# A change to a kernel

A Trainium2 kernel in raw Bass. Each change is traced through the code before it is run; then its result is given, and at the end why.

## The inputs

The reference program's inputs, by name, type and shape:

~~~text
x: float32 [4, 512, 256]
ctx_1024: float32 [4, 512, 256]
L0_xattn_Wq: float32 [256, 256]
L0_xattn_bq: float32 [256]
L0_xattn_Wk: float32 [256, 256]
L0_xattn_bk: float32 [256]
L0_xattn_Wv: float32 [256, 256]
L0_xattn_bv: float32 [256]
L0_xattn_Wo: float32 [256, 256]
L0_xattn_bo: float32 [256]
L0_ffn_gate_w: float32 [8, 256]
L0_ffn_gate_b: float32 [8]
L0_ffn_w0: float32 [8, 512, 256]
L0_ffn_b0: float32 [8, 512]
L0_ffn_w1: float32 [8, 512, 256]
L0_ffn_b1: float32 [8, 512]
L0_ffn_w2: float32 [8, 256, 512]
L0_ffn_b2: float32 [8, 256]
~~~

## The kernel

This version passes the check below. Parts that the changes do not touch are left out, as marked.

~~~python
from contextlib import ExitStack
import concourse.bass as bass
from concourse import mybir
P = 128
ALU = mybir.AluOpType
ACT = mybir.ActivationFunctionType
F32 = mybir.dt.float32
F32R = mybir.dt.float32r
BF16 = mybir.dt.bfloat16
I32 = mybir.dt.int32
U32 = mybir.dt.uint32
AX_X = mybir.AxisListType.X
B, L, D = 4, 512, 256
H, HD = 16, 16
E, FH = 8, 512
TOPK = 3
HALF = L // 2
DT = D // P
TILES = B * L // P
TPB = L // P
NPAIR = B * H
EPS = 1e-5
KINDS = 4
BLOCKS = (2 * B * L + E * (P - 1)) // P
RING = 3
BLOCKS_PAD = BLOCKS + 2
ROW = D + E
# ... lines 28 to 31 left out
PAD = -3.0e38
# ... lines 33 to 36 left out
C_IND = C_ID + P
C_TRI = C_IND + 16
# ... lines 39 to 45 left out
def build(nc, x, ctx_in, wqkvo, bqk, bvo, gate_w, gate_b, w_01, w_2, b_ffn, tabs, const, out):
    with ExitStack() as ctx:
        def sem(name):
            return ctx.enter_context(nc.semaphore(name))
        KB16 = TILES * D * 4
        AT_WH, AT_WL, AT_W2 = 0, E * W01 * 4, 2 * E * W01 * 4
        AT_C, AT_F = AT_WH + E * W01 * 2, AT_WH + E * W01 * 2 + KB16
        AT_D, AT_E = AT_WL + E * W01 * 2, AT_WL + E * W01 * 2 + KB16
        AT_XS, AT_G = AT_W2, AT_W2 + KB16
        AT_B = AT_W2 + E * W2 * 4
        AT_TABS = AT_B + TILES * ROW * 4
        AT_WATT = AT_TABS + C_TABS * 4
        AT_RT = AT_WATT + 4 * DT * D * 4
# ... lines 59 to 62 left out
        def at(name, offset, shape, dt=F32):
            return nc.alloc_sbuf_tensor_at(name, shape, dt, offset=base + offset)
        small_at = [AT_SMALL]
        def small(name, shape, dt=F32):
            t = at(name, small_at[0], shape, dt)
            n = 4
            for m in shape[1:]:
                n *= m
            small_at[0] += (n + 31) // 32 * 32
            return t
# ... lines 73 to 80 left out
        head_sum = cst[:, C_IND:C_TRI]
        before = cst[:, C_TRI:C_ONE]
# ... lines 83 to 89 left out
        wq, wk, wv, wo = (w_att[:, n] for n in range(4))
# ... lines 91 to 93 left out
        v_bias = at("v_bias", AT_RT, [1, D])
# ... lines 95 to 99 left out
        xs = at("xs", AT_XS, [P, TILES, D])
        buf_b = at("buf_b", AT_B, [P, TILES * ROW])
        buf_c = at("buf_c", AT_C, [P, TILES * D])
        buf_d = at("buf_d", AT_D, [P, TILES * D])
        buf_e = at("buf_e", AT_E, [P, TILES * D])
        buf_f = at("buf_f", AT_F, [P, TILES * D])
        buf_g = at("buf_g", AT_G, [P, TILES * D])
        HALF_E = DT * FH
        EARLY = 4
        raw_a = [at(f"raw_a{n}", AT_G + n * HALF_E * 4, [P, HALF_E])[:, :] for n in range(4)]
        raw_b = [at(f"raw_b{n}", AT_WATT + n * HALF_E * 4, [P, HALF_E])[:, :] for n in range(2)]
        xn = buf_b[:, 0:TILES * D].rearrange("p (t d) -> p t d", d=D)
        v_spec = buf_b[:, 0:B * KINDS * D].rearrange("p (b k j) -> p b k j", b=B, k=KINDS)
        xn2 = buf_b[:, :].rearrange("p (t r) -> p t r", r=ROW)
        cs = buf_c[:, :].rearrange("p (t d) -> p t d", d=D)
        x_spec = buf_c[:, :].rearrange("p (c b f) -> p c b f", c=DT, b=B)
        uv_x = buf_d[:, :].rearrange("p (b o c d) -> p b o c d", b=B, o=2, c=2)
        q_spec = [buf_d[:, n * 2048:n * 2048 + 1024].rearrange("p (c f) -> p c f", c=DT) for n in range(2)]
        k_spec = [buf_d[:, n * 2048 + 1024:n * 2048 + 2048].rearrange("p (c f) -> p c f", c=DT) for n in range(2)]
        y_tmp = [buf_d[:, n * 512:n * 512 + 512] for n in range(4)]
# ... lines 120 to 129 stand in the diff
        c_eo = buf_e[0:NPAIR, 2 * W_:2 * W_ + L]
        c_exp = buf_e[0:NPAIR, 3 * W_:3 * W_ + L]
        c_mask = buf_e[0:NPAIR, 4 * W_:4 * W_ + L]
        c_w = buf_e[0:NPAIR, 5 * W_:5 * W_ + L]
        w_uv = buf_e[0:NPAIR, 6 * W_:6 * W_ + L]
        top8 = small("top8", [P, 8])
        top3 = small("top3", [P, 8])
        t_neg = small("t_neg", [P, 4])
# ... lines 138 to 145 stand in the diff
        r8 = small("r8", [P, 6, E])
        nbt = small("nbt", [P, E * TILES])
        slot_f = small("slot_f", [P, 2 * TILES])
        slot_i = small("slot_i", [P, 3, 2 * TILES], I32)
        slot_b = small("slot_b", [P, 2, 2 * TILES])
        pos_hot = buf_g[:, 0:2 * TILES * P // 2].bitcast(BF16).rearrange("p (n s) -> p n s", s=P)
        blk_hot = buf_g[:, TILES * P:TILES * P + 2 * TILES * 3 * BLOCKS // 2].bitcast(BF16).rearrange(
            "p (n v s) -> p n v s", v=3, s=BLOCKS)
        eb_t = buf_g[:, 0:BLOCKS_PAD * E]
        eb = small("eb", [P, BLOCKS_PAD])
        eb_i = small("eb_i", [P, BLOCKS_PAD], I32)
        e_hot = small("e_hot", [P, BLOCKS_PAD])
        idx_f = small("idx_f", [P, 3, BLOCKS])
        idx = small("idx", [P, 2, BLOCKS_PAD], I32)
# ... lines 160 to 165 stand in the diff
        YB_AT = (RING + 1) * FH
        yb = [ring[:, YB_AT + n * D:YB_AT + (n + 1) * D] for n in range(RING)]
        XG_AT = YB_AT + RING * D
        xg = [ring[:, XG_AT + n * ROW:XG_AT + (n + 1) * ROW] for n in range(RING)]
        xt_hi = at("xt_hi", AT_TABS, [P, DT, P], F32R)
        xt_lo = at("xt_lo", AT_TABS + D * 4, [P, DT, P], F32R)
        f_bias = at("f_bias", AT_TABS + 2 * D * 4, [P, BCOLS], F32R)
        bhot = [at(f"bhot{n}", AT_BHOT + n * P * 4, [P, P], F32R) for n in range(RING)]
        xn2_dram = nc.dram_tensor("xn2_dram", [B * L, ROW], F32).ap()
        out_rows = out.rearrange("b l d -> (b l) d")
        ps = [ctx.enter_context(nc.psum_tensor(f"ps{n}", [P, 512], F32)) for n in range(8)]
        s_cst, s_watt, s_small, s_fb = sem("s_cst"), sem("s_watt"), sem("s_small"), sem("s_fb")
        s_x = [sem(f"s_xin{b}") for b in range(B)]
        s_c = [sem(f"s_cin{b}") for b in range(B)]
        s_uvc, s_uvx = sem("s_uvc"), sem("s_uvx")
        s_xn, s_xbo = sem("s_xn"), sem("s_xbo")
        s_var, s_sd = sem("s_var"), sem("s_sd")
        s_fill, s_evac = sem("s_fill"), sem("s_evac")
        s_bias = sem("s_bias")
        s_prod, s_heads, s_pt = sem("s_prod"), sem("s_heads"), sem("s_pt")
        s_corr, s_ceo = sem("s_corr"), sem("s_ceo")
        s_neg, s_exp, s_wuv = sem("s_neg"), sem("s_exp"), sem("s_wuv")
        s_wtr, s_wt, s_wsp, s_wse, s_wtab = sem("s_wtr"), sem("s_wt"), sem("s_wsp"), sem("s_wse"), sem("s_wtab")
        s_yre, s_yim, s_vb = sem("s_yre"), sem("s_yim"), sem("s_vb")
        s_z, s_zc, s_zt, s_o, s_x1 = sem("s_z"), sem("s_zc"), sem("s_zt"), sem("s_o"), sem("s_x1")
        s_xn2, s_gt, s_gtc, s_lg = sem("s_xn2"), sem("s_gt"), sem("s_gtc"), sem("s_lg")
        s_m12, s_rexp, s_hot, s_rank = sem("s_m12"), sem("s_rexp"), sem("s_hot"), sem("s_rank")
        s_wcol, s_rowd, s_outd = sem("s_wcol"), sem("s_rowd"), sem("s_outd")
# ... lines 194 to 200 stand in the diff
        s_atp, s_atc, s_yp, s_yb = sem("s_atp"), sem("s_atc"), sem("s_yp"), sem("s_yb")
        s_sc = sem("s_sc")
        block = ctx.enter_context(nc.Block())
        def chain(eng, step):
            n = [0]
            def link(ins):
                n[0] += 1
# ... lines 208 to 215 stand in the diff
            xv = x.rearrange("b (a p) d -> b p a d", p=P)
            for b in range(B):
                sp.dma_start(cs[:, b * TPB:(b + 1) * TPB, :], cv[b]).then_inc(s_c[b], 16)
                sp.dma_start(xs[:, b * TPB:(b + 1) * TPB, :], xv[b]).then_inc(s_x[b], 16)
            for n in range(2 * EARLY):
                if n >= 4:
                    sp.wait_ge(s_lo, n - 3)
                sp.dma_start(raw_a[n % 4], w_01[n // 2][:, (n % 2) * HALF_E:(n % 2 + 1) * HALF_E]).then_inc(
                    s_raw[n % 4], 16)
            sp.wait_ge(s_lo, 2 * EARLY)
            sp.dma_start(bias_raw[0:E, :], b_ffn).then_inc(s_fb, 16)
            sp.dma_start(bias_raw[32:32 + E, :], b_ffn).then_inc(s_fb, 16)
            for n in range(2 * EARLY, 2 * E):
                m = n - 2 * EARLY
                if m == 0:
                    sp.wait_ge(s_o, TILES // 2)
                if m == 2:
                    ov = out.rearrange("b (a p) d -> b p a d", p=P)
                    for b in range(B):
                        sp.wait_ge(s_x1, 2 * (b + 1))
                        sp.dma_start(ov[b], xs[:, b * TPB:(b + 1) * TPB, :]).then_inc(s_outd, 16)
                if m >= 2:
                    sp.wait_ge(s_lo, n - 1)
                sp.dma_start(raw_b[m % 2], w_01[n // 2][:, (n % 2) * HALF_E:(n % 2 + 1) * HALF_E]).then_inc(
                    s_raw[4 + m % 2], 16)
            sp.wait_ge(s_wcol, 1)
            sp.dma_start(xn2_dram.rearrange("(t p) r -> p t r", p=P), xn2).then_inc(s_rowd, 16)
        @block.gpsimd
        def _(pool):
            link = chain(pool, p_step)
            def split_lo(n, raw):
                pool.wait_ge(s_hi, n + 1)
                c = slice(n * HALF_E, (n + 1) * HALF_E)
                nc.gpsimd.tensor_tensor(wl[:, c], raw[:, :], wh[:, c].bitcast(F32), ALU.subtract).then_inc(s_lo, 1)
            for b in range(B):
                pool.wait_ge(s_c[b], 16)
                lo, hi = cs[:, b * TPB:b * TPB + 2, :], cs[:, b * TPB + 2:b * TPB + 4, :]
                nc.gpsimd.tensor_tensor(uv_c[:, b, 0], lo, hi, ALU.add).then_inc(s_uvc, 1)
                nc.gpsimd.tensor_tensor(uv_c[:, b, 1], lo, hi, ALU.subtract).then_inc(s_uvc, 1)
            pool.wait_ge(s_small, 16 * 5)
            nc.gpsimd.tensor_scalar(qk_bias[:, :, :], qk_bias[:, :, :], float(L), None, ALU.mult).then_inc(s_bias, 1)
            nc.gpsimd.tensor_scalar(v_bias[:, :], v_bias[:, :], float(L), None, ALU.mult).then_inc(s_bias, 1)
            for n in range(2 * EARLY):
                split_lo(n, raw_a[n % 4])
# ... lines 260 to 268 stand in the diff
                wre2 = w_re2[:, :, b * H:(b + 1) * H].unsqueeze(3).broadcast_to([P, 2, H, HD])
                t3 = y_tmp[2].rearrange("p (o h e) -> p o h e", o=2, e=HD)
                t4 = y_tmp[3].rearrange("p (o h e) -> p o h e", o=2, e=HD)
                yim = y_spec[b % 2].rearrange("p (o r) (h e) -> p o r h e", o=2, e=HD)[:, :, 1]
                for o in range(2):
                    nc.gpsimd.tensor_tensor(t3[:, o], v[:, o, 0], wim[:, o], ALU.mult)
                    ins = nc.gpsimd.tensor_tensor(t4[:, o], v[:, o, 1], wre2[:, o], ALU.mult)
                link(ins)
                if b >= 2:
                    pool.wait_ge(s_z, DT * (b - 1))
# ... lines 279 to 286 stand in the diff
            def gather(i):
                nc.gpsimd.indirect_dma_start(
                    out=xg[i % RING], out_offset=None, in_=xn2_dram,
                    in_offset=bass.IndirectOffsetOnAxis(idx[:, 0, i:i + 1], axis=0)).then_inc(s_xg[i % RING], 16)
            pool.wait_ge(s_idx, 1)
# ... lines 292 to 299 stand in the diff
                nc.gpsimd.indirect_dma_start(
# ... lines 301 to 308 stand in the diff
            act.dma_start(tab[:, :], tabs).then_inc(s_cst, 16)
            act.dma_start(cst[:, :], const).then_inc(s_cst, 16)
            act.dma_start(w_att[:, :, :, :].rearrange("p n c j -> p n (c j)"),
                          wqkvo.rearrange("n p m -> p n m")).then_inc(s_watt, 16)
            act.dma_start(qk_bias[:, :, :].rearrange("p n c -> p (n c)"), bqk).then_inc(s_small, 16)
            act.dma_start(v_bias[:, :], bvo[0:1, :]).then_inc(s_small, 16)
            act.dma_start(o_bias[:, :], bvo[1:2, :].broadcast_to([P, D])).then_inc(s_small, 16)
            act.dma_start(gw[:, :, :], gate_w.rearrange("(c p) e -> p c e", p=P)).then_inc(s_small, 16)
            act.dma_start(gb[:, :], gate_b.broadcast_to([P, E])).then_inc(s_small, 16)
            def copy(o, i):
                return nc.scalar.activation(o, i, ACT.Copy)
            def split_hi(n, raw, ready, count):
                act.wait_ge(ready, count)
                copy(wh[:, n * HALF_E:(n + 1) * HALF_E], raw[:, :]).then_inc(s_hi, 1)
            def root(n):
                act.wait_ge(s_var, n + 1)
# ... lines 325 to 405 stand in the diff
            act.wait_ge(s_idxp, 1)
            act.dma_start(w2[:, E * W2 // 2:].rearrange("p (e w) -> p e w", w=W2),
                          w_2[E // 2:E].rearrange("e p w -> p e w")).then_inc(s_w2, 16)
            act.wait_ge(s_slot, 2)
            xt_out(0, 0)
# ... lines 411 to 422 left out
            with act.Fori(RING, BLOCKS - RING, RING) as i0:
                for n in range(RING):
                    step(i0 + n, n)
            for n in range(RING):
                step(BLOCKS - RING + n, n, ahead=RING - n)
        @block.vector
# ... lines 429 to 451 stand in the diff
                link(tt(ltmp[:, c], rstd[:, c], rstd[:, c], ALU.mult))
# ... lines 453 to 502 stand in the diff
            link(nc.vector.max(top8[0:NPAIR, :], corr[:, 0:L]))
            ts(t_neg[0:NPAIR, 0:1], top8[0:NPAIR, 0:1], -1.0, None, ALU.mult).then_inc(s_neg, 1)
            link(nc.vector.tensor_copy(top3[0:NPAIR, 0:TOPK], top8[0:NPAIR, 0:TOPK]))
            link(nc.vector.match_replace(rest, top3[0:NPAIR, :], corr, 3.0e38))
            tt(c_mask, rest[:, 0:L], corr[:, 0:L], ALU.not_equal)
            dve.wait_ge(s_exp, 2)
            link(nc.vector.tensor_reduce(t_exp[0:NPAIR, 3:4], t_exp[0:NPAIR, 0:TOPK], AX_X, ALU.add))
            link(nc.vector.reciprocal(t_neg[0:NPAIR, 1:2], t_exp[0:NPAIR, 3:4]))
            link(nc.vector.scalar_tensor_tensor(out=c_w, in0=c_mask, scalar=t_neg[0:NPAIR, 1:2], in1=c_exp,
# ... lines 512 to 517 stand in the diff
            link(nc.vector.tensor_copy(w_re2[0:1, 0, :], w_spec[0:1, 1, :]))
            nc.vector.memset(w_spec[0:1, 1, :], 0.0).then_inc(s_wtab, 1)
            dve.wait_ge(s_wtab, 1)
            dve.wait_ge(s_vb, 1)
            def y_re(b):
                v = v_spec[:, b].rearrange("p (o r) (h e) -> p o r h e", o=2, e=HD)
                w = w_spec[:, :, b * H:(b + 1) * H].rearrange("p (o r) h -> p o r h", o=2)
                t1 = y_tmp[0].rearrange("p (o h e) -> p o h e", o=2, e=HD)
                t2 = y_tmp[1].rearrange("p (o h e) -> p o h e", o=2, e=HD)
                yre = y_spec[b % 2].rearrange("p (o r) (h e) -> p o r h e", o=2, e=HD)[:, :, 0]
                for o in range(2):
                    wre = w[:, o, 0, :].unsqueeze(2).broadcast_to([P, H, HD])
                    wim = w[:, o, 1, :].unsqueeze(2).broadcast_to([P, H, HD])
                    tt(t1[:, o], v[:, o, 0], wre, ALU.mult)
                    ins = tt(t2[:, o], v[:, o, 1], wim, ALU.mult)
                link(ins)
                if b >= 2:
                    dve.wait_ge(s_z, DT * (b - 1))
                for o in range(2):
# ... lines 537 to 568 stand in the diff
            for r in (0, 32):
                ins = nc.vector.tensor_copy(bias_hi[r:r + E, :], bias_raw[r:r + E, :])
            link(ins)
            nc.vector.tensor_copy(f_bias[0:E, :], bias_hi[0:E, :])
            link(tt(f_bias[32:32 + E, :], bias_raw[32:32 + E, :], bias_hi[32:32 + E, :].bitcast(F32), ALU.subtract))
# ... lines 574 to 579 left out
            dve.wait_ge(s_lg, TILES // 2)
            link(tt(te(lg), te(ps[2][:, 0:TILES * E]), over_t(gb[:, :]), ALU.add))
            for src, mask, k in ((lg, m1, 0), (lg2, m2, 1)):
                link(nc.vector.tensor_reduce(r16[:, k, :], te(src), AX_X, ALU.max))
                link(tt(te(rtmp), te(src), over_e(r16[:, k, :]), ALU.is_equal))
                link(nc.vector.scalar_tensor_tensor(out=te(cand), in0=te(rtmp), scalar=-float(E),
                                                    in1=over_t(iota[:, 0:E]), op0=ALU.mult, op1=ALU.add))
# ... lines 587 to 591 left out
            tt(r16[:, 2, :], r16[:, 1, :], r16[:, 0, :], ALU.subtract).then_inc(s_m12, 1)
# ... lines 593 to 600 left out
            dve.wait_ge(s_xn2, B)
            tt(xn2[:, :, D:ROW], te(cum_a), te(cum_b), ALU.add).then_inc(s_wcol, 1)
# ... lines 603 to 607 left out
            src, dst = cum_a, cum_b
            sh = 1
            while sh < TILES:
# ... lines 611 to 613 left out
                src, dst = dst, src
# ... lines 615 to 635 left out
            nc.vector.tensor_copy(eb_i[:, :], eb[:, :]).then_inc(s_slot, 1)
            ts(e_hot[:, :], eb[:, :], bias_row, None, ALU.is_equal).then_inc(s_slot, 1)
# ... lines 638 to 668 left out
            nc.vector.tensor_copy(idx[:, 1, 0:BLOCKS], idx_f[:, 1, :]).then_inc(s_idx, 1)
            def bias_hot(i, n):
                ts(bhot[n][:, :], ones, e_hot[:, bass.ds(i, 1)], None, ALU.mult).then_inc(s_bh, 1)
            def xt_low(i):
                dve.wait_ge(s_xth, i + 1)
                tt(xt_lo[:, :, :].rearrange("p c t -> p (c t)"), ps[4][:, 0:D],
                   xt_hi[:, :, :].rearrange("p c t -> p (c t)").bitcast(F32), ALU.subtract).then_inc(s_xtc, 1)
            def gate(i, n):
                dve.wait_ge(s_sil, i + 1)
                dve.wait_ge(s_h0, i + 1)
                tt(sil[n], sil[n], ps[2][:, :], ALU.mult).then_inc(s_act, 1)
            def act_out(i, n):
                dve.wait_ge(s_atp, i + 1)
                nc.vector.tensor_copy(act_t.rearrange("p c t -> p (c t)"), ps[5][:, :]).then_inc(s_atc, 1)
# ... lines 683 to 700 left out
        def _(pe):
            mm = nc.tensor.matmul
            fills = [0]
            def fill_start():
                if fills[0] >= 4:
                    pe.wait_ge(s_evac, fills[0] - 3)
                bank = ps[fills[0] % 4]
                fills[0] += 1
                return bank
            def spectra(uv, ready):
                for b in range(B):
                    pe.wait_ge(ready, 2 * (b + 1))
                    for dt in range(DT):
                        bank = fill_start()
                        for o in range(2):
                            for c in range(2):
                                ins = mm(bank[:, o * 256:(o + 1) * 256], uv[:, b, o, c, dt * P:(dt + 1) * P],
                                         fwd[:, o, c, :], start=(c == 0), stop=(c == 1))
                        ins.then_inc(s_fill, 1)
            pe.wait_ge(s_cst, 32)
# ... lines 721 to 747 stand in the diff
                for w, spec in ((wk, c_spec), (wq, x_spec)):
                    for jt in range(DT):
                        bank = fill_start()
                        for dt in range(DT):
                            ins = mm(bank[:, :], w[:, dt, jt * P:(jt + 1) * P], spec[:, dt, b, :],
                                     start=(dt == 0), stop=(dt == DT - 1))
                        ins.then_inc(s_fill, 1)
                if b:
                    heads(b - 1)
            heads(B - 1)
            pe.wait_ge(s_pt, 1)
            for o in range(2):
                for r in range(2):
# ... lines 761 to 766 stand in the diff
                                          ident[0:NPAIR, 0:NPAIR])
            ins.then_inc(s_wtr, 1)
            pe.wait_ge(s_wt, 1)
            for k in range(KINDS):
                o, r = divmod(k, 2)
                for c in range(2):
                    ins = mm(ps[7][:, k * NPAIR:(k + 1) * NPAIR], fwd[:, o, c, r * P:(r + 1) * P],
                             w_t[:, 2 * o + c, :], start=(c == 0), stop=(c == 1))
            ins.then_inc(s_wsp, 1)
            def back(b):
                pe.wait_ge(s_yre, b + 1)
                pe.wait_ge(s_yim, b + 1)
                for jt in range(DT):
                    n = b * DT + jt
                    if n >= 4:
                        pe.wait_ge(s_zc, n - 3)
                    for o in range(2):
                        for r in range(2):
                            ins = mm(ps[n % 4][:, o * 256:(o + 1) * 256],
                                     y_spec[b % 2][:, 2 * o + r, jt * P:(jt + 1) * P], inv[:, 2 * o + r, :],
# ... lines 787 to 793 stand in the diff
                        pe.wait_ge(s_wse, 1)
                    if n >= 4:
                        pe.wait_ge(s_x1, n - 3)
                    for t in range(2):
                        for jt in range(DT):
                            at = (2 * m + t) * P
                            ins = mm(ps[4 + n % 4][:, t * 256:(t + 1) * 256], zt[:, jt, b, at:at + P], wo[:, jt, :],
                                     start=(jt == 0), stop=(jt == DT - 1))
                    ins.then_inc(s_o, 1)
# ... lines 803 to 807 left out
            def gate_rows(n):
                pe.wait_ge(s_gtc, n + 1)
                for t in range(2):
                    for c in range(DT):
                        ins = mm(ps[2][:, (2 * n + t) * E:(2 * n + t + 1) * E], gate_t[:, n % 2, t * DT + c, :],
                                 gw[:, c, :], start=(c == 0), stop=(c == DT - 1))
                ins.then_inc(s_lg, 1)
            pe.wait_ge(s_zc, DT * B)
            pe.wait_ge(s_small, 16 * 5)
            for n in range(TILES // 2):
                pe.wait_ge(s_xn2, n // 2 + 1)
                if n >= 2:
                    pe.wait_ge(s_gtc, n - 1)
# ... lines 821 to 824 left out
                ins.then_inc(s_gt, 1)
# ... lines 826 to 830 left out
            mm(ps[3][:, P:2 * P], ones, cand, start=True, stop=True).then_inc(s_rank, 1)
# ... lines 832 to 845 left out
            def hidden(half, n, bank, e, done):
# ... lines 847 to 852 left out
                ins.then_inc(done, 1)
# ... lines 854 to 858 left out
            def y_in(i, n, e):
                if not (isinstance(i, int) and i == 0):
                    pe.wait_ge(s_yb, i)
# ... lines 862 to 890 left out
            pe.wait_ge(s_lo, 2 * E)
# ... lines 892 to 897 left out
            pe.wait_ge(s_w2, 32)
# ... lines 899 to 966 left out
~~~

## The check

Each version is built for the chip and then run in the instruction-level simulator with its race detector on. The run must end, and the outputs must be finite and agree with the reference within bounds. A version can fail by a data race, a semaphore race, a deadlock, NaN or inf, wrong values, a read of memory that it has not written, or a refusal by the build. The simulator fills memory that was never written with NaN and refuses most reads of bytes that still belong to an earlier tile.

## Change 1, to the kernel above

~~~diff
--- before.py
+++ after.py
@@ -120,10 +120,11 @@
         c_spec = buf_e[:, :].rearrange("p (c b f) -> p c b f", c=DT, b=B)
         zt = buf_e[:, :].rearrange("p (c b t) -> p c b t", c=DT, b=B)
         uv_c = buf_f[:, :].rearrange("p (b o c d) -> p b o c d", b=B, o=2, c=2)
-        prod = [[buf_f[:, (n * 2 + m) * 1024:(n * 2 + m + 1) * 1024].rearrange("p (c f) -> p c f", c=DT)
-                 for m in range(2)] for n in range(2)]
+        same, cross = (buf_f[:, n * 1024:n * 1024 + 1024].rearrange("p (c f) -> p c f", c=DT) for n in range(2))
+        prod = [buf_f[:, 2048 + n * 1024:3072 + n * 1024].rearrange("p (c k f) -> p c k f", c=DT, k=KINDS)
+                for n in range(2)]
         y_spec = [buf_f[:, n * 1024:n * 1024 + 1024].rearrange("p (k j) -> p k j", k=KINDS) for n in range(2)]
-        z_tmp = [buf_c[:, n * 512:n * 512 + 512] for n in range(2)]
+        z_tmp = [buf_c[:, n * 512:n * 512 + 512] for n in range(4)]
         W_ = L + 8
         corr = buf_e[0:NPAIR, 0:W_]
         rest = buf_e[0:NPAIR, W_:2 * W_]
@@ -138,8 +139,10 @@
         t_exp = small("t_exp", [P, 4])
         nyq = small("nyq", [P, DT])
         stats = small("stats", [P, TILES, 6])
-        ln = small("ln", [P, 6, TILES])
-        mean, var, sd, rstd, nmr, ltmp = (ln[:, n] for n in range(6))
+        moments = small("moments", [P, TILES, 2])
+        ln = small("ln", [P, 5, TILES])
+        var, sd, rstd, nmr, ltmp = (ln[:, n] for n in range(5))
+        warm = small("warm", [P, 1])
         rt = at("rt", AT_RT, [P, 12, TILES * E])
         lg, lg2, m1, m2, cum_a, cum_b, tot, rank, rtmp, cand = (rt[:, n] for n in range(10))
         r16 = small("r16", [P, 8, TILES])
@@ -160,6 +163,7 @@
         gate_t = buf_g[:, 0:1024].rearrange("p (n c t) -> p n c t", n=2, c=DT * 2)
         bias_raw = buf_g[0:64, 1024:1024 + BCOLS]
         bias_hi = at("bias_hi", AT_G + 4 * (1024 + BCOLS), [64, BCOLS], F32R)
+        gate_w_of = [small(f"gate_w_of{n}", [P, 1]) for n in range(RING)]
         ring = at("ring", AT_B, [P, RING * (FH + D + ROW) + FH])
         sil = [ring[:, n * FH:(n + 1) * FH] for n in range(RING)]
         act_t = ring[:, RING * FH:(RING + 1) * FH].rearrange("p (c t) -> p c t", c=FH // P)
@@ -194,7 +198,8 @@
         s_slot, s_idxp, s_idx = sem("s_slot"), sem("s_idxp"), sem("s_idx")
         v_step, p_step = sem("v_step"), sem("p_step")
         s_raw = [sem(f"s_raw{n}") for n in range(6)]
-        s_hi, s_lo, s_w2, s_xth = sem("s_hi"), sem("s_lo"), sem("s_w2"), sem("s_xth")
+        s_hi, s_lo, s_w2, s_xth, s_gate = sem("s_hi"), sem("s_lo"), sem("s_w2"), sem("s_xth"), sem("s_gate")
+        s_rstd, s_warm, s_used, s_zt2 = sem("s_rstd"), sem("s_warm"), sem("s_used"), sem("s_zt2")
         s_xg = [sem(f"s_xg{n}") for n in range(RING)]
         s_xtp, s_xtc, s_bh = sem("s_xtp"), sem("s_xtc"), sem("s_bh")
         s_h1, s_h0, s_sil, s_act = sem("s_h1"), sem("s_h0"), sem("s_sil"), sem("s_act")
@@ -208,8 +213,8 @@
                 ins.then_inc(step, 1)
                 eng.wait_ge(step, n[0])
             return link
-        N_C, N_X, N_V = DT * B, 2 * DT * B, 2 * DT * B + 2 * B
-        FILLS = N_V + 2 * DT * B
+        N_C, N_X, N_QK = DT * B, 2 * DT * B, 4 * DT * B
+        FILLS = N_QK + 2 * B
         @block.sync
         def _(sp):
             cv = ctx_in.rearrange("b (a p) d -> b p a d", p=P)
@@ -260,9 +265,7 @@
             pool.wait_ge(s_xn, B)
             for t in range(TILES):
                 nc.gpsimd.tensor_tensor(xs[:, t, :], xs[:, t, :], o_bias[:, :], ALU.add).then_inc(s_xbo, 1)
-            pool.wait_ge(s_wtab, 1)
-            pool.wait_ge(s_vb, 1)
-            for b in range(B):
+            def y_im(b):
                 v = v_spec[:, b].rearrange("p (o r) (h e) -> p o r h e", o=2, e=HD)
                 w = w_spec[:, :, b * H:(b + 1) * H].rearrange("p (o r) h -> p o r h", o=2)
                 wim = w[:, :, 1, :].unsqueeze(3).broadcast_to([P, 2, H, HD])
@@ -279,8 +282,21 @@
                 for o in range(2):
                     ins = nc.gpsimd.tensor_tensor(yim[:, o], t3[:, o], t4[:, o], ALU.add)
                 ins.then_inc(s_yim, 1)
-                if b < B - 1:
-                    pool.wait_ge(s_yim, b + 1)
+                pool.wait_ge(s_yim, b + 1)
+            def z_second(b):
+                for jt in range(DT):
+                    n = b * DT + jt
+                    pool.wait_ge(s_zc, n + 1)
+                    z = z_tmp[n % 4]
+                    nc.gpsimd.tensor_tensor(zt[:, jt, b, HALF:L], z[:, 0:HALF], z[:, HALF:L],
+                                            ALU.subtract).then_inc(s_zt2, 1)
+            pool.wait_ge(s_wtab, 1)
+            pool.wait_ge(s_vb, 1)
+            y_im(0)
+            for b in range(B):
+                if b + 1 < B:
+                    y_im(b + 1)
+                z_second(b)
             pool.wait_ge(s_o, TILES // 2)
             for n in range(2 * EARLY, 2 * E):
                 split_lo(n, raw_b[n % 2])
@@ -292,8 +308,13 @@
             pool.wait_ge(s_rowd, 16)
             for i in range(RING):
                 gather(i)
+            pool.wait_ge(s_gate, 1)
+            gather(RING)
             pool.wait_ge(s_outd, 16 * B)
             for i in range(BLOCKS):
+                if i + RING + 1 < BLOCKS:
+                    pool.wait_ge(s_gate, i + 2)
+                    gather(i + RING + 1)
                 pool.wait_ge(s_yb, i + 1)
                 if i:
                     pool.wait_ge(s_sc, 16 * i)
@@ -301,8 +322,6 @@
                     out=out_rows, out_offset=bass.IndirectOffsetOnAxis(idx[:, 1, i:i + 1], axis=0),
                     in_=yb[i % RING], in_offset=None, bounds_check=B * L - 1, oob_is_err=False,
                     compute_op=ALU.add).then_inc(s_sc, 16)
-                if i + RING < BLOCKS:
-                    gather(i + RING)
             pool.wait_ge(s_sc, 16 * BLOCKS)
         @block.scalar
         def _(act):
@@ -325,81 +344,115 @@
                 b = n % B
                 nc.scalar.activation(sd[:, b * TPB:(b + 1) * TPB], var[:, b * TPB:(b + 1) * TPB],
                                      ACT.Sqrt).then_inc(s_sd, 1)
-            for b in range(B):
-                root(b)
-            for n in range(4):
-                split_hi(n, raw_a[n], s_raw[n], 16)
-            for n in range(FILLS):
-                if n in (8, 12, 16, 20):
-                    m = 4 + (n - 8) // 4
-                    split_hi(m, raw_a[m % 4], s_raw[m % 4], 32)
+            def norm(n, src, dst, done):
+                b = n % B
+                act.wait_ge(s_rstd, n + 1)
+                for t in range(b * TPB, (b + 1) * TPB):
+                    ins = nc.scalar.activation(dst[:, t, 0:D], src[:, t, :], ACT.Identity,
+                                               scale=rstd[:, t:t + 1], bias=nmr[:, t:t + 1])
+                ins.then_inc(done, 1)
+            def evacuate(n):
                 act.wait_ge(s_fill, n + 1)
                 bank = ps[n % 4]
                 if n < N_C:
-                    dst, src = c_spec[:, n % DT, n // DT, :], bank[:, :]
+                    dst = c_spec[:, n % DT, n // DT, :]
                 elif n < N_X:
                     m = n - N_C
                     if m == 0:
                         act.wait_ge(s_uvc, 2 * B)
-                    dst, src = x_spec[:, m % DT, m // DT, :], bank[:, :]
-                elif n < N_V:
-                    m = n - N_X
-                    if m == 0:
+                    dst = x_spec[:, m % DT, m // DT, :]
+                elif n < N_QK:
+                    b, m = divmod(n - N_X, 2 * DT)
+                    if b == 0 and m == 0:
                         act.wait_ge(s_uvx, 2 * B)
+                    if b >= 2 and m == 0:
+                        act.wait_ge(s_used, b - 1)
+                    dst = (k_spec, q_spec)[m // DT][b % 2][:, m % DT, :]
+                else:
+                    m = n - N_QK
                     dst = v_spec[:, m // 2, 2 * (m % 2):2 * (m % 2) + 2, :].rearrange("p k j -> p (k j)")
-                    src = bank[:, :]
-                else:
-                    b, m = divmod(n - N_V, 2 * DT)
-                    if b >= 2 and m == 0:
-                        act.wait_ge(s_prod, 2 * (b - 1))
-                    dst = (k_spec, q_spec)[m // DT][b % 2][:, m % DT, :]
-                    src = bank[:, :]
-                copy(dst, src).then_inc(s_evac, 1)
+                copy(dst, bank[:, :]).then_inc(s_evac, 1)
+            def warm_up(func, n):
+                act.wait_ge(s_warm, n)
+                nc.scalar.activation(warm[:, :], warm[:, :], func).then_inc(s_warm, 1)
+            root(0)
+            for b in range(B):
+                if b + 1 < B:
+                    evacuate(2 * b)
+                    root(b + 1)
+                norm(b, xs, xn, s_xn)
+                if b + 1 < B:
+                    evacuate(2 * b + 1)
+            warm_up(ACT.Exp, 1)
+            for n in range(N_C - 2, N_QK):
+                evacuate(n)
+                if n >= N_X and n % 2 == 0:
+                    m = (n - N_X) // 2
+                    split_hi(m, raw_a[m % 4], s_raw[m % 4], 16 * (m // 4 + 1))
             act.wait_ge(s_heads, B)
             copy(pt[:, :, :].rearrange("p k n -> p (k n)"), ps[4][:, 0:KINDS * NPAIR]).then_inc(s_pt, 1)
             act.wait_ge(s_corr, 1)
             nc.scalar.activation(c_eo, ps[5][0:NPAIR, :], ACT.Copy, scale=1.0 / HD).then_inc(s_ceo, 1)
+            for n in range(N_QK, N_QK + 3):
+                evacuate(n)
             act.wait_ge(s_neg, 1)
             nc.scalar.activation(c_exp, corr[:, 0:L], ACT.Exp, bias=t_neg[0:NPAIR, 0:1]).then_inc(s_exp, 1)
             nc.scalar.activation(t_exp[0:NPAIR, 0:TOPK], top8[0:NPAIR, 0:TOPK], ACT.Exp,
                                  bias=t_neg[0:NPAIR, 0:1]).then_inc(s_exp, 1)
+            warm_up(ACT.Sqrt, 2)
+            for n in range(N_QK + 3, FILLS):
+                evacuate(n)
             act.wait_ge(s_wtr, 1)
             copy(w_t[:, :, :].rearrange("p c n -> p (c n)"), ps[6][:, 0:4 * NPAIR]).then_inc(s_wt, 1)
             act.wait_ge(s_wsp, 1)
             copy(w_spec[:, :, :].rearrange("p k n -> p (k n)"), ps[7][:, 0:KINDS * NPAIR]).then_inc(s_wse, 1)
-            for n in range(DT * B):
-                act.wait_ge(s_z, n + 1)
-                if n >= 2:
-                    act.wait_ge(s_zt, 2 * (n - 1))
-                copy(z_tmp[n % 2], ps[n % 4][:, :]).then_inc(s_zc, 1)
-            for b in range(B):
+            def z_out(b):
+                for n in range(b * DT, (b + 1) * DT):
+                    act.wait_ge(s_z, n + 1)
+                    if n >= 4:
+                        act.wait_ge(s_zt, n - 3)
+                        act.wait_ge(s_zt2, n - 3)
+                    copy(z_tmp[n % 4], ps[n % 4][:, :]).then_inc(s_zc, 1)
+            def gate_out(b):
+                for n in (2 * b, 2 * b + 1):
+                    act.wait_ge(s_gt, n + 1)
+                    if n == 0:
+                        act.wait_ge(s_lo, 2 * EARLY)
+                    if n >= 2:
+                        act.wait_ge(s_lg, n - 1)
+                    copy(gate_t[:, n % 2].rearrange("p c t -> p (c t)"), ps[n % 2][:, :]).then_inc(s_gtc, 1)
+            for b in range(3):
+                z_out(b)
+            root(B)
+            z_out(3)
+            norm(B, xs, xn2, s_xn2)
+            for b in range(1, B):
                 root(B + b)
-                if b == B - 2:
-                    act.wait_ge(s_o, TILES // 2)
-                if b >= B - 2:
-                    m = 2 * EARLY + b - (B - 2)
-                    split_hi(m, raw_b[m % 2], s_raw[4 + m % 2], 16)
-            for n in range(TILES // 2):
-                act.wait_ge(s_gt, n + 1)
-                if n == 0:
-                    act.wait_ge(s_lo, 2 * EARLY)
-                if n >= 2:
-                    act.wait_ge(s_lg, n - 1)
-                copy(gate_t[:, n % 2].rearrange("p c t -> p (c t)"), ps[n % 2][:, :]).then_inc(s_gtc, 1)
-            for n in range(2 * EARLY + 2, 2 * E):
-                split_hi(n, raw_b[n % 2], s_raw[4 + n % 2], 16 * ((n - 2 * EARLY) // 2 + 1))
+                if b > 1:
+                    gate_out(b - 2)
+                norm(B + b, xs, xn2, s_xn2)
+            gate_out(B - 2)
+            gate_out(B - 1)
+            warm_up(ACT.Exp, 3)
             act.wait_ge(s_m12, 1)
             nc.scalar.activation(r16[:, 3, :], r16[:, 2, :], ACT.Exp).then_inc(s_rexp, 1)
+            warm_up(ACT.Silu, 4)
+            for n in range(2 * EARLY, 2 * E):
+                split_hi(n, raw_b[n % 2], s_raw[4 + n % 2], 16 * ((n - 2 * EARLY) // 2 + 1))
             def xt_out(i, n):
+                e = act.value_load(eb_i[0:1, bass.ds(i, 1)], min_val=0, max_val=E - 1)
                 act.wait_ge(s_xtp, i + 1)
                 copy(xt_hi[:, :, :].rearrange("p c t -> p (c t)"), ps[4][:, 0:D]).then_inc(s_xth, 1)
+                if not (isinstance(i, int) and i < RING):
+                    act.wait_ge(s_yb, i - RING + 1)
+                copy(gate_w_of[n][:, :], xg[n][:, bass.ds(D + e, 1)]).then_inc(s_gate, 1)
             def silu(i, n):
                 act.wait_ge(s_h1, i + 1)
                 nc.scalar.activation(sil[n], ps[0][:, :], ACT.Silu).then_inc(s_sil, 1)
             def y_out(i, n):
-                e = act.value_load(eb_i[0:1, bass.ds(i, 1)], min_val=0, max_val=E - 1)
                 act.wait_ge(s_yp, i + 1)
-                nc.scalar.activation(yb[n], ps[6][:, 0:D], ACT.Copy, scale=xg[n][:, bass.ds(D + e, 1)]).then_inc(s_yb, 1)
+                act.wait_ge(s_gate, i + 1)
+                nc.scalar.activation(yb[n], ps[6][:, 0:D], ACT.Copy, scale=gate_w_of[n][:, :]).then_inc(s_yb, 1)
             act.wait_ge(s_outd, 16 * B)
             act.dma_start(w2[:, 0:E * W2 // 2].rearrange("p (e w) -> p e w", w=W2),
                           w_2[0:E // 2].rearrange("e p w -> p e w")).then_inc(s_w2, 16)
@@ -429,23 +482,17 @@
         def _(dve):
             link = chain(dve, v_step)
             tt, ts = nc.vector.tensor_tensor, nc.vector.tensor_scalar
-            def ln_stats(b, src, n):
+            def ln_stats(b, src):
                 for t in range(b * TPB, (b + 1) * TPB):
                     ins = nc.vector.bn_stats(stats[:, t, :], src[:, t, :])
                 link(ins)
+                for t in range(b * TPB, (b + 1) * TPB):
+                    ins = nc.vector.bn_aggr(moments[:, t, :], stats[:, t, :])
+                link(ins)
                 c = slice(b * TPB, (b + 1) * TPB)
-                me, mo = stats[:, c, 1], stats[:, c, 4]
-                se, so = stats[:, c, 2], stats[:, c, 5]
-                tt(mean[:, c], me, mo, ALU.add)
-                tt(ltmp[:, c], me, mo, ALU.subtract)
-                link(tt(var[:, c], se, so, ALU.add))
-                ts(mean[:, c], mean[:, c], 0.5, None, ALU.mult)
-                link(nc.vector.scalar_tensor_tensor(out=ltmp[:, c], in0=ltmp[:, c], scalar=0.25,
-                                                    in1=ltmp[:, c], op0=ALU.mult, op1=ALU.mult))
-                link(nc.vector.scalar_tensor_tensor(out=var[:, c], in0=var[:, c], scalar=1.0 / D,
-                                                    in1=ltmp[:, c], op0=ALU.mult, op1=ALU.add))
-                ts(var[:, c], var[:, c], EPS, None, ALU.add).then_inc(s_var, 1)
-            def ln_norm(b, src, dst, n):
+                ts(var[:, c], moments[:, c, 1], EPS, None, ALU.add).then_inc(s_var, 1)
+            def ln_scale(n):
+                b = n % B
                 c = slice(b * TPB, (b + 1) * TPB)
                 dve.wait_ge(s_sd, n + 1)
                 link(nc.vector.reciprocal(rstd[:, c], sd[:, c]))
@@ -453,50 +500,52 @@
                 link(tt(ltmp[:, c], ltmp[:, c], var[:, c], ALU.mult))
                 link(ts(ltmp[:, c], ltmp[:, c], -0.5, 1.5, ALU.mult, ALU.add))
                 link(tt(rstd[:, c], rstd[:, c], ltmp[:, c], ALU.mult))
-                link(nc.vector.scalar_tensor_tensor(out=nmr[:, c], in0=mean[:, c], scalar=-1.0,
-                                                    in1=rstd[:, c], op0=ALU.mult, op1=ALU.mult))
-                for t in range(b * TPB, (b + 1) * TPB):
-                    ins = ts(dst[:, t, 0:D], src[:, t, :], rstd[:, t:t + 1], nmr[:, t:t + 1], ALU.mult, ALU.add)
-                return ins
+                nc.vector.scalar_tensor_tensor(out=nmr[:, c], in0=moments[:, c, 0], scalar=-1.0,
+                                               in1=rstd[:, c], op0=ALU.mult, op1=ALU.mult).then_inc(s_rstd, 1)
             def uv(b):
+                dve.wait_ge(s_xn, b + 1)
                 lo, hi = xn[:, b * TPB:b * TPB + 2, :], xn[:, b * TPB + 2:b * TPB + 4, :]
                 tt(uv_x[:, b, 0], lo, hi, ALU.add).then_inc(s_uvx, 1)
                 tt(uv_x[:, b, 1], lo, hi, ALU.subtract).then_inc(s_uvx, 1)
+            nc.vector.memset(warm[:, :], 0.0).then_inc(s_warm, 1)
             for b in range(B):
                 dve.wait_ge(s_x[b], 16)
-                ln_stats(b, xs, b)
+                ln_stats(b, xs)
                 if b:
-                    ln_norm(b - 1, xs, xn, b - 1).then_inc(s_xn, 1)
-                    dve.wait_ge(s_xn, b)
-                    uv(b - 1)
-            ln_norm(B - 1, xs, xn, B - 1).then_inc(s_xn, 1)
-            dve.wait_ge(s_xn, B)
+                    ln_scale(b - 1)
+                if b > 1:
+                    uv(b - 2)
+            ln_scale(B - 1)
+            uv(B - 2)
             uv(B - 1)
             dve.wait_ge(s_bias, 2)
             for b in range(B):
-                dve.wait_ge(s_evac, N_V + 2 * DT * (b + 1))
+                dve.wait_ge(s_evac, N_X + 2 * DT * (b + 1))
                 q, k = q_spec[b % 2], k_spec[b % 2]
                 tt(q[:, :, 0], q[:, :, 0], qk_bias[:, 0, :], ALU.add)
                 tt(k[:, :, 0], k[:, :, 0], qk_bias[:, 1, :], ALU.add)
                 link(nc.vector.tensor_copy(nyq[:, :], k[:, :, P]))
                 link(nc.vector.memset(k[:, :, P:P + 1], 0.0))
-                if b >= 2:
-                    dve.wait_ge(s_heads, b - 1)
-                tt(prod[b % 2][0], q, k, ALU.mult).then_inc(s_prod, 1)
-                dve.wait_ge(s_prod, 2 * b + 1)
+                link(tt(same, q, k, ALU.mult))
                 link(nc.vector.tensor_copy(k[:, :, 0], nyq[:, :]))
                 for jt in range(DT):
                     qs = q[:, jt].rearrange("p (o r f) -> p o r f", o=2, r=2)
                     ks = k[:, jt].rearrange("p (o r f) -> p o r f", o=2, r=2)
-                    ss = prod[b % 2][1][:, jt].rearrange("p (o r f) -> p o r f", o=2, r=2)
+                    ss = cross[:, jt].rearrange("p (o r f) -> p o r f", o=2, r=2)
                     tt(ss[:, :, 0], qs[:, :, 1], ks[:, :, 0], ALU.mult)
                     ins = tt(ss[:, :, 1], qs[:, :, 0], ks[:, :, 1], ALU.mult)
-                ins.then_inc(s_prod, 1)
-            for b in range(B):
-                ins = tt(v_spec[0:1, b, 0, :], v_spec[0:1, b, 0, :], v_bias[:, :], ALU.add)
-            ins.then_inc(s_vb, 1)
+                ins.then_inc(s_used, 1)
+                if b >= 2:
+                    dve.wait_ge(s_heads, b - 1)
+                dve.wait_ge(s_used, b + 1)
+                for src, r, op in ((same, 0, ALU.add), (cross, 1, ALU.subtract)):
+                    v = src.rearrange("p c (o r f) -> p c o r f", o=2, r=2)
+                    for jt in range(DT):
+                        o = prod[b % 2][:, jt].rearrange("p (o r) f -> p o r f", o=2)
+                        tt(o[:, :, r], v[:, jt, :, 0], v[:, jt, :, 1], op).then_inc(s_prod, 1)
+                dve.wait_ge(s_prod, 2 * DT * (b + 1))
             nc.vector.memset(corr[:, L:W_], PAD)
-            nc.vector.memset(top3[0:NPAIR, :], PAD)
+            link(nc.vector.memset(top3[0:NPAIR, :], PAD))
             dve.wait_ge(s_ceo, 1)
             tt(corr[:, 0:HALF], c_eo[:, 0:HALF], c_eo[:, HALF:L], ALU.add)
             link(tt(corr[:, HALF:L], c_eo[:, 0:HALF], c_eo[:, HALF:L], ALU.subtract))
@@ -512,6 +561,10 @@
                                                 op0=ALU.mult, op1=ALU.mult))
             tt(w_uv[:, 0:HALF], c_w[:, 0:HALF], c_w[:, HALF:L], ALU.add).then_inc(s_wuv, 1)
             tt(w_uv[:, HALF:L], c_w[:, 0:HALF], c_w[:, HALF:L], ALU.subtract).then_inc(s_wuv, 1)
+            dve.wait_ge(s_evac, FILLS)
+            for b in range(B):
+                ins = tt(v_spec[0:1, b, 0, :], v_spec[0:1, b, 0, :], v_bias[:, :], ALU.add)
+            ins.then_inc(s_vb, 1)
             dve.wait_ge(s_wse, 1)
             link(nc.vector.tensor_copy(w_re2[:, :, :],
                                        w_spec[:, :, :].rearrange("p (o r) n -> p o r n", o=2)[:, :, 0]))
@@ -537,32 +590,37 @@
                     ins = tt(yre[:, o], t1[:, o], t2[:, o], ALU.subtract)
                 ins.then_inc(s_yre, 1)
                 dve.wait_ge(s_yre, b + 1)
-            def z_halves(b):
+            def z_first(b):
                 for jt in range(DT):
                     n = b * DT + jt
                     dve.wait_ge(s_zc, n + 1)
-                    z = z_tmp[n % 2]
+                    z = z_tmp[n % 4]
                     tt(zt[:, jt, b, 0:HALF], z[:, 0:HALF], z[:, HALF:L], ALU.add).then_inc(s_zt, 1)
-                    tt(zt[:, jt, b, HALF:L], z[:, 0:HALF], z[:, HALF:L], ALU.subtract).then_inc(s_zt, 1)
             def residual(b):
                 for m in range(2):
                     n = 2 * b + m
                     dve.wait_ge(s_o, n + 1)
                     v = xs[:, 2 * n:2 * n + 2, :].rearrange("p t d -> p (t d)")
                     tt(v, v, ps[4 + n % 4][:, :], ALU.add).then_inc(s_x1, 1)
+                dve.wait_ge(s_x1, 2 * (b + 1))
+                ln_stats(b, xs)
+            dve.wait_ge(s_xbo, TILES)
             y_re(0)
-            for b in range(B):
-                if b + 1 < B:
-                    y_re(b + 1)
-                z_halves(b)
-            dve.wait_ge(s_xbo, TILES)
-            for b in range(B):
-                residual(b)
-                dve.wait_ge(s_x1, 2 * (b + 1))
-                ln_stats(b, xs, B + b)
-                if b:
-                    ln_norm(b - 1, xs, xn2, B + b - 1).then_inc(s_xn2, 1)
-            ln_norm(B - 1, xs, xn2, 2 * B - 1).then_inc(s_xn2, 1)
+            y_re(1)
+            z_first(0)
+            y_re(2)
+            z_first(1)
+            residual(0)
+            y_re(3)
+            z_first(2)
+            ln_scale(B)
+            residual(1)
+            z_first(3)
+            ln_scale(B + 1)
+            residual(2)
+            ln_scale(B + 2)
+            residual(3)
+            ln_scale(B + 3)
             dve.wait_ge(s_fb, 32)
             dve.wait_ge(s_z, DT * B)
             nc.vector.memset(f_bias[:, :].bitcast(F32), 0.0)
@@ -721,27 +779,14 @@
             spectra(uv_c, s_uvc)
             spectra(uv_x, s_uvx)
             pe.wait_ge(s_watt, 16)
-            pe.wait_ge(s_evac, N_C)
-            for b in range(B):
-                for o in range(2):
-                    bank = fill_start()
-                    for r in range(2):
-                        k = 2 * o + r
-                        for dt in range(DT):
-                            ins = mm(bank[:, r * 256:(r + 1) * 256], c_spec[:, dt, b, k * P:(k + 1) * P],
-                                     wv[:, dt, :], start=(dt == 0), stop=(dt == DT - 1))
-                    ins.then_inc(s_fill, 1)
             def heads(b):
-                for k in range(KINDS):
-                    o, r = divmod(k, 2)
+                for r in range(2):
                     for jt in range(DT):
-                        dst = ps[4][:, k * NPAIR + b * H + jt * 8:k * NPAIR + b * H + jt * 8 + 8]
-                        pr = prod[b % 2][r][:, jt]
-                        pe.wait_ge(s_prod, 2 * b + 1 + r)
-                        for m in range(2):
-                            sign = 8 * (r * m)
-                            at = (2 * o + m) * P
-                            ins = mm(dst, pr[:, at:at + P], head_sum[:, sign:sign + 8], start=(m == 0), stop=(m == 1))
+                        pe.wait_ge(s_prod, 2 * DT * b + DT * r + jt + 1)
+                        for o in range(2):
+                            k = 2 * o + r
+                            dst = ps[4][:, k * NPAIR + b * H + jt * 8:k * NPAIR + b * H + jt * 8 + 8]
+                            ins = mm(dst, prod[b % 2][:, jt, k, :], head_sum[:, 0:8], start=True, stop=True)
                 ins.then_inc(s_heads, 1)
             pe.wait_ge(s_evac, N_X)
             for b in range(B):
@@ -761,6 +806,15 @@
                     ins = mm(ps[5][0:NPAIR, o * 256:(o + 1) * 256], pt[:, 2 * o + r, :], inv[:, 2 * o + r, :],
                              start=(r == 0), stop=(r == 1))
             ins.then_inc(s_corr, 1)
+            for b in range(B):
+                for o in range(2):
+                    bank = fill_start()
+                    for r in range(2):
+                        k = 2 * o + r
+                        for dt in range(DT):
+                            ins = mm(bank[:, r * 256:(r + 1) * 256], c_spec[:, dt, b, k * P:(k + 1) * P],
+                                     wv[:, dt, :], start=(dt == 0), stop=(dt == DT - 1))
+                    ins.then_inc(s_fill, 1)
             pe.wait_ge(s_wuv, 2)
             for c in range(4):
                 ins = nc.tensor.transpose(ps[6][:, c * NPAIR:(c + 1) * NPAIR], w_uv[:, c * P:(c + 1) * P],
@@ -787,7 +841,8 @@
                                      start=(r == 0), stop=(r == 1))
                     ins.then_inc(s_z, 1)
             def out_proj(b):
-                pe.wait_ge(s_zt, 2 * DT * (b + 1))
+                pe.wait_ge(s_zt, DT * (b + 1))
+                pe.wait_ge(s_zt2, DT * (b + 1))
                 for m in range(2):
                     n = 2 * b + m
                     if n == 3:
~~~

### Trace

1. Hunks in order.
- Views: `same, cross` at buf_f 0:2048, `prod` at buf_f 2048:4096, four `z_tmp` slots in buf_c 0:2048. `c_spec`, `corr` and `rest` in buf_e stay.
- Small tiles: `moments`, five-row `ln`, `warm`, three `gate_w_of`.
- Semaphores: `s_gate`, `s_rstd`, `s_warm`, `s_used`, `s_zt2`. `N_V` goes; `N_QK` = 32, `FILLS` = 40.
- GpSimd: `y_im`, `z_second`, gathers issued one block earlier behind `s_gate`.
- ScalarE: `norm`, reordered `evacuate`, warm-ups, V evacuations around `c_eo` and `c_exp`, `z_out`, `gate_out`, gate copy.
- VectorE: `bn_aggr`, `ln_scale`, combined `prod`, later v bias, `z_first`, interleaved residuals.
- TensorE: V fills move from before K/Q to after `s_corr`; `heads` uses one matmul per target; `out_proj` waits on both z halves.

2. LayerNorm. `ln_stats` links `bn_stats`, links `bn_aggr`, and computes `var`. `root(n)` waits `s_var` n+1. `ln_scale(n)` waits `s_sd` n+1 and ends with `s_rstd`. `norm` waits `s_rstd` n+1. For n=0 ScalarE runs root(0), then fill 0, root(1), then norm(0). VectorE needs s_sd 1 before ln_scale(0), and has already issued stats(1), so no cycle appears. `uv(b)` waits `s_xn` b+1. In the second pass, ln_scale(4) needs root(4), which follows z_out(2). z_out(2) writes n=4 and 5, needing s_zt 1 and 2, given by z_first(0). This closes.

3. Fill numbering. Context fills are 0..7, x fills 8..15, K/Q 16..31, V 32..39. ScalarE evacuates 0..5 in the norm loop, 6..31 next, 32..34 after `c_eo`, and 35..39 after both exps. TensorE issues K then Q, matching `(k_spec, q_spec)[m // DT]`. Fill n waits `s_evac` n-3, so a bank is free on reuse. The counts agree. VectorE waits `N_X + 4*(b+1)`: 20 for b=0, 32 for b=3. Correct.

4. Does `prod` get overwritten early? Batch b writes slot b%2 after `s_heads` b-1 for b≥2, so heads(0) has finished before batch 2 writes. `same` is linked and `cross` is covered by `s_used` b+1. `s_prod` rises 4 per batch; heads reads jt=0, r=0 at 4b+1 and jt=1, r=1 at 4b+4, in the order VectorE increments. q/k slots are rewritten by ScalarE after `s_used` b-1. `head_sum[:, 0:8]` is the positive half, with the sign now in `ALU.subtract`. Closed.

5. What do the moved V fills read? They read `c_spec[:, dt, b, k * P:(k + 1) * P]`. `c_spec` is `buf_e[:, :]` shaped `(c b f)` with c=2, b=4, f=512. So c=0 takes columns 512b to 512b+511 and c=1 takes 2048+512b onward, on all 128 partitions. The question is whether buf_e still holds that when the fills run.

6. Writers into buf_e around that time, with `W_` = 520 and partitions 0..63:
- `corr` 0..519, `rest` 520..1039, `c_eo` 1040..1551, `c_exp` 1560..2071, `c_mask` 2080..2591, `c_w` 2600..3111, `w_uv` 3120..3631.
Before the change, V fills ran ahead of K/Q, so c_spec was dead once batch 3's K was evacuated. Now `for b in range(B)` of V comes after `ins.then_inc(s_corr, 1)`.

7. First conflicting write: after the product loop VectorE issues `nc.vector.memset(corr[:, L:W_], PAD)`, columns 512..519. Fill 34 (b=1, o=0) with dt=0, k=0 reads columns 512..639 on all partitions. Is anything ordering them? TensorE's waits before fill 34 are `s_prod` 16 (incremented before the memset), `s_pt` 1 and `s_evac` 31. The memset carries no increment; the following `link` raises `v_step`, on which TensorE does not wait. ScalarE, between its `s_heads` wait and the `s_pt` increment, waits on nothing VectorE signals after the memset. Its next wait on VectorE is `s_neg`, after the evacuations of 32..34. So no chain joins the memset to fill 34, in either direction. Also, VectorE waits for `s_ceo` only after the memset. The pair is unordered, on overlapping bytes.

8. Second conflict: ScalarE waits `s_corr` 1 and writes `c_eo`, columns 1040..1551. Fills 32..35 wait only for `s_evac` up to 32, all given before c_eo. Fills 32..35 at dt=0 use columns 0..1023 and at dt=1 columns 2048..3071, so c_eo itself misses them. Fill 36 (b=2) reads 1024..1535 and waits `s_evac` 33, raised by evacuation of fill 32, which ScalarE issues after c_eo. So fill 36 reads correlation data in place of the context spectrum on partitions 0..63: wrong even where ordered.

9. Third conflict: after `s_ceo`, VectorE writes `corr` 0..511, which fills 32 and 33 read at dt=0. `s_ceo` says nothing about those fills being finished, and VectorE's next wait on TensorE or ScalarE is `s_exp`. That write is unordered against fills 32 and 33 as well. `rest` (520..1039) likewise overlaps fills 34 and 35, and `c_exp` and `c_mask` reach other batches. The Trainium skill's architecture page states that engines run independently and meet only through semaphores, so issue position gives nothing here.

10. Remaining places. V evacuations write buf_b over `xn`; `s_uvx` 8 was met before fill 16's evacuation, so xn is dead. `z_tmp` four slots: `z_out` waits `s_zt` and `s_zt2` n-3, each raised once per n. `y_spec` reuses `same`/`cross`, dead by then. `out_proj` needs DT*(b+1) on both. `zt` in buf_e starts after `s_z`, later than all V fills.

11. `s_warm`: memset gives 1, then waits 1, 2, 3, 4 in ScalarE order, values 0, 1, 1, e: finite. Gather for block i+4 waits `s_gate` i+2, raised after ScalarE waited `s_xtp` for block i+1, whose xg slot it reuses. `gate_w_of[n]` is rewritten after `s_yb` i-2. Small growth is about 192 bytes; the limit's lines are left out.

12. Weighing. The V matmuls read c_spec after its bytes became scratch. The unordered memset against fill 34, and `corr` against fills 32 and 33, hold on every schedule as missing edges, and the race detector is on. Wrong values from fill 36 would follow but only show at the output comparison. The forecast is a data race in buf_e between VectorE's correlation scratch and TensorE's V fills.

Verdict before the run: it fails with a data race (chance of passing: 3 in 100).

### Result

The version failed with a data race.

~~~text
RaceCondition: Single-core race (core 0)
READ(buf_e_68) without proper synchronization with prior op WRITE(buf_e_68) which is DVE instruction #126, but this READ is only synchronized with DVE instructions through #125.
Prior Instruction I-1341 : DVE Memset wait:S[s_prod]>=16 out=[dt.float32@buf_e_68_set+512:[[4096, 64], [1, 8]]] mode=Const constant=4284592614 
Current Instruction I-1951 :  PE Matmult wait:S[s_evac]>=31 out=[dt.float32@ps2_set:[[512, 128], [1, 256]]] in=[dt.float32@w_att_54_set+1024:[[2048, 128], [1, 256]], dt.float32@buf_e_68_set+512:[[4096, 128], [1, 128]]] start_tensor_calc=True stop_tensor_calc=False tile_size=(128, 128) tile_position=(0, 0) 
~~~

## Trying a fix

Step 7 found it. Instruction #126, I-1341, is its PAD memset at `buf_e+512`; I-1951, reading 128 columns there behind `s_evac>=31`, is its fill 34. Steps 8 and 9 add later overlaps. The repair must keep `c_spec` intact, so all seven scratch views go to `buf_c`.

~~~diff
--- before.py
+++ after.py
@@ -127,11 +127,11 @@
         z_tmp = [buf_c[:, n * 512:n * 512 + 512] for n in range(4)]
         W_ = L + 8
-        corr = buf_e[0:NPAIR, 0:W_]
-        rest = buf_e[0:NPAIR, W_:2 * W_]
-        c_eo = buf_e[0:NPAIR, 2 * W_:2 * W_ + L]
-        c_exp = buf_e[0:NPAIR, 3 * W_:3 * W_ + L]
-        c_mask = buf_e[0:NPAIR, 4 * W_:4 * W_ + L]
-        c_w = buf_e[0:NPAIR, 5 * W_:5 * W_ + L]
-        w_uv = buf_e[0:NPAIR, 6 * W_:6 * W_ + L]
+        corr = buf_c[0:NPAIR, 0:W_]
+        rest = buf_c[0:NPAIR, W_:2 * W_]
+        c_eo = buf_c[0:NPAIR, 2 * W_:2 * W_ + L]
+        c_exp = buf_c[0:NPAIR, 3 * W_:3 * W_ + L]
+        c_mask = buf_c[0:NPAIR, 4 * W_:4 * W_ + L]
+        c_w = buf_c[0:NPAIR, 5 * W_:5 * W_ + L]
+        w_uv = buf_c[0:NPAIR, 6 * W_:6 * W_ + L]
         top8 = small("top8", [P, 8])
         top3 = small("top3", [P, 8])
~~~

VectorE reaches the memset after `s_evac` 32, so every Q fill has finished with `x_spec`; ScalarE writes `c_eo` after the same fills. The scratch ends at column 3631 of 4096. `z_tmp` overwrites its first 2048 columns only after `s_z`, which follows `s_yre` and so all scratch use. `zt` still follows the V fills. Nothing is added to space or counts. The remaining risk is a later fault in the mixture-of-experts loop, partly left out, that this race hid. Chance of passing: 82 in 100.

The patched version passed the check.

The run confirms that moving the seven scratch views to `buf_c` clears the reported race and that no later fault appears under this check; the patched version was not run on a chip. The patch cures the fault: `c_spec` stays intact until the V fills have read it, no wait is added, and the later V fills are kept. It gives up nothing of the change, and the printed code shows no other place to mend.

## Why change 1 failed

The V fills read `c_spec` in `buf_e` at a point where VectorE and ScalarE already use those bytes as correlation scratch. The deciding rule is the message's own: a read must be synchronized with the prior write of its bytes. TensorE's knowledge of VectorE ends at `s_prod` 16, met just before the memset.

Formerly the V fills came before K/Q. VectorE then waited for `s_evac` at `N_V + 2 * DT * (b + 1)`, 40 for the last batch, so every V read had finished.

A chip would be harmed: nothing holds the memset back until fill 34 has read its columns, and fill 36 would read `c_eo` data, since its wait on `s_evac` 33 puts it after that write (not run).

The trace in hindsight. Step 7 decided it, and its counts and columns recompute correctly.

Step 8 is false in one number: "fill 36 (b=2) reads 1024..1535". Fill 36 is o=0, so k is 0 and 1 and at dt=0 it reads 1024..1279; 1280..1535 belongs to fill 37. The overlap with `c_eo`, 1040..1551, remains.

The failing run settles the missing edge of step 7. It ended with that report, before the read by fill 36 in step 8, and it reported nothing of the `corr` race in step 9; the patched version has neither fault, since the scratch leaves `buf_e`. Step 11 left the small-tile limit to omitted lines, and the run shows the build went through.

To carry over. When a block of matmuls is moved later, list every view that shares bytes with what it reads, and check that each write meant to come after those reads is still ordered after them at the new place. Include small padding memsets. A wait that only puts the write before the read would quiet a race report but leave the read with wrong data.
